# First version of a raw Bass kernel for the conditioned S5 and feed-forward block: hand-placed semaphores, split float32r matmuls, and the next block's front half interleaved with the feed-forward loop

A Trainium2 kernel in raw Bass, reviewed for correctness before it was run.

## The reference

~~~python
import numpy as np
import jax
import jax.numpy as jnp
def _softmax(x, axis=-1):
    return jax.nn.softmax(x, axis=axis)
def _gelu(x):
    return jax.nn.gelu(x, approximate=True)
def _silu(x):
    return jax.nn.silu(x)
def _sigmoid(x):
    return jax.nn.sigmoid(x)
def _layernorm(x, axis=-1, eps=1e-05):
    m = jnp.mean(x, axis=axis, keepdims=True)
    v = jnp.var(x, axis=axis, keepdims=True)
    return (x - m) / jnp.sqrt(v + eps)
def _scatter_add(tgt, idx, src, axis=0):
    return tgt.at[idx].add(src)
def _segment_sum(src, seg, n):
    return jax.ops.segment_sum(src, seg, n)
kernel_name = 'mk_cond_seq_d1_seqx_r2_1c7d14'
def setup_inputs(seed: int=0):
    np.random.seed(seed)
    _w = jnp.asarray
    def _rec_inputs():
        import jax
        import jax.numpy as jnp
        _rk = jax.random.key(seed)
        x = -0.0003929 + 0.9999 * jax.random.normal(jax.random.fold_in(_rk, 1), (4, 1024, 512), jnp.float32)
        _lenS = 1024 - jax.random.randint(jax.random.fold_in(_rk, 7), (4,), 0, max(1, 1024 // 4) + 1, jnp.int32)
        _lenS2 = 1024 - jax.random.randint(jax.random.fold_in(_rk, 8), (4,), 0, max(1, 1024 // 4) + 1, jnp.int32)
        cond_1024 = 0.00782532 + 1.00527 * jax.random.normal(jax.random.fold_in(_rk, 11), (4, 512), jnp.float32)
        return (x, cond_1024)
    x, cond_1024 = _rec_inputs()
    def _L0_cond_setup():
        import jax, jax.numpy as jnp
        import numpy as np
        B, L, D, P = (8, 1024, 512, 128)
        def _ln(x):
            m = x.mean(-1, keepdims=True)
            v = x.var(-1, keepdims=True)
            return (x - m) * jax.lax.rsqrt(v + 1e-05)
        def _s5(u, Lam_re, Lam_im, B_re, B_im, C_re, C_im, D_diag, log_step):
            Lam = Lam_re + 1j * Lam_im
            dt = jnp.exp(log_step)
            Lam_bar = jnp.exp(Lam * dt)
            Bc = B_re + 1j * B_im
            B_bar = ((Lam_bar - 1.0) / Lam)[:, None] * Bc
            Bu = jnp.einsum('bld,pd->blp', u.astype(B_bar.dtype), B_bar)
            A = jnp.broadcast_to(Lam_bar, Bu.shape)
            def binop(e1, e2):
                a1, b1 = e1
                a2, b2 = e2
                return (a1 * a2, a2 * b1 + b2)
            _, xs = jax.lax.associative_scan(binop, (A, Bu), axis=1)
            Cc = C_re + 1j * C_im
            return 2.0 * jnp.einsum('blp,dp->bld', xs, Cc).real + D_diag * u
        key = jax.random.key(seed)
        ks = jax.random.split(key, 16)
        inp = {'y': jax.random.normal(ks[0], (B, L, D), jnp.float32), 't': jax.random.normal(ks[1], (B, D), jnp.float32), 'Wm': jax.random.normal(ks[2], (D, 6 * D), jnp.float32) * 0.02, 'bm': jax.random.normal(ks[3], (6 * D,), jnp.float32) * 0.02, 'Lam_re': -0.5 * jnp.ones((P,), jnp.float32), 'Lam_im': jnp.pi * jnp.arange(P, dtype=jnp.float32), 'B_re': jax.random.normal(ks[4], (P, D), jnp.float32) / np.sqrt(D), 'B_im': jax.random.normal(ks[5], (P, D), jnp.float32) / np.sqrt(D), 'C_re': jax.random.normal(ks[6], (D, P), jnp.float32) / np.sqrt(P), 'C_im': jax.random.normal(ks[7], (D, P), jnp.float32) / np.sqrt(P), 'D_diag': jax.random.normal(ks[8], (D,), jnp.float32), 'log_step': jax.random.uniform(ks[9], (P,), jnp.float32, np.log(0.001), np.log(0.1)), 'Wc': jax.random.normal(ks[10], (D, 2 * D), jnp.float32) * 0.02, 'bc': jax.random.normal(ks[11], (2 * D,), jnp.float32) * 0.02, 'W1': jax.random.normal(ks[12], (D, 4 * D), jnp.float32) / np.sqrt(D), 'b1': jnp.zeros((4 * D,), jnp.float32), 'W2': jax.random.normal(ks[13], (4 * D, D), jnp.float32) / np.sqrt(4 * D) * 0.1, 'b2': jnp.zeros((D,), jnp.float32)}
        return inp
    _L0_cond_all = _L0_cond_setup()
    _L0_cond_in = {k: v for k, v in _L0_cond_all.items() if k in ('Wm', 'bm', 'Lam_re', 'Lam_im', 'B_re', 'B_im', 'C_re', 'C_im', 'D_diag', 'log_step', 'Wc', 'bc', 'W1', 'b1', 'W2', 'b2')}
    del _L0_cond_all
    return {'x': x, 'cond_1024': cond_1024, 'L0_cond_Wm': _L0_cond_in['Wm'], 'L0_cond_bm': _L0_cond_in['bm'], 'L0_cond_Lam_re': _L0_cond_in['Lam_re'], 'L0_cond_Lam_im': _L0_cond_in['Lam_im'], 'L0_cond_B_re': _L0_cond_in['B_re'], 'L0_cond_B_im': _L0_cond_in['B_im'], 'L0_cond_C_re': _L0_cond_in['C_re'], 'L0_cond_C_im': _L0_cond_in['C_im'], 'L0_cond_D_diag': _L0_cond_in['D_diag'], 'L0_cond_log_step': _L0_cond_in['log_step'], 'L0_cond_Wc': _L0_cond_in['Wc'], 'L0_cond_bc': _L0_cond_in['bc'], 'L0_cond_W1': _L0_cond_in['W1'], 'L0_cond_b1': _L0_cond_in['b1'], 'L0_cond_W2': _L0_cond_in['W2'], 'L0_cond_b2': _L0_cond_in['b2']}
def reference(x, cond_1024, L0_cond_Wm, L0_cond_bm, L0_cond_Lam_re, L0_cond_Lam_im, L0_cond_B_re, L0_cond_B_im, L0_cond_C_re, L0_cond_C_im, L0_cond_D_diag, L0_cond_log_step, L0_cond_Wc, L0_cond_bc, L0_cond_W1, L0_cond_b1, L0_cond_W2, L0_cond_b2):
    import jax
    import jax.numpy as jnp
    def _L0_cond_ref(y, t, Wm, bm, Lam_re, Lam_im, B_re, B_im, C_re, C_im, D_diag, log_step, Wc, bc, W1, b1, W2, b2):
        import jax, jax.numpy as jnp
        import numpy as np
        B, L, D, P = (8, 1024, 512, 128)
        def _ln(x):
            m = x.mean(-1, keepdims=True)
            v = x.var(-1, keepdims=True)
            return (x - m) * jax.lax.rsqrt(v + 1e-05)
        def _s5(u, Lam_re, Lam_im, B_re, B_im, C_re, C_im, D_diag, log_step):
            Lam = Lam_re + 1j * Lam_im
            dt = jnp.exp(log_step)
            Lam_bar = jnp.exp(Lam * dt)
            Bc = B_re + 1j * B_im
            B_bar = ((Lam_bar - 1.0) / Lam)[:, None] * Bc
            Bu = jnp.einsum('bld,pd->blp', u.astype(B_bar.dtype), B_bar)
            A = jnp.broadcast_to(Lam_bar, Bu.shape)
            def binop(e1, e2):
                a1, b1 = e1
                a2, b2 = e2
                return (a1 * a2, a2 * b1 + b2)
            _, xs = jax.lax.associative_scan(binop, (A, Bu), axis=1)
            Cc = C_re + 1j * C_im
            return 2.0 * jnp.einsum('blp,dp->bld', xs, Cc).real + D_diag * u
        mod = t @ Wm + bm
        shift_a, scale_a, gate_a, shift_ff, scale_ff, gate_ff = jnp.split(mod, 6, axis=-1)
        y_mod = _ln(y) * (1 + scale_a[:, None]) + shift_a[:, None]
        a_y = _s5(y_mod, Lam_re, Lam_im, B_re, B_im, C_re, C_im, D_diag, log_step)
        y = y + gate_a[:, None] * a_y
        cond = t @ Wc + bc
        scale_c, shift_c = jnp.split(cond, 2, axis=-1)
        y_norm = _ln(y) * (1 + scale_c[:, None]) + shift_c[:, None]
        y_mod = y_norm * (1 + scale_ff[:, None]) + shift_ff[:, None]
        h = jax.nn.gelu(y_mod @ W1 + b1)
        ff_y = h @ W2 + b2
        return y + gate_ff[:, None] * ff_y
    x = _L0_cond_ref(x, cond_1024, L0_cond_Wm, L0_cond_bm, L0_cond_Lam_re, L0_cond_Lam_im, L0_cond_B_re, L0_cond_B_im, L0_cond_C_re, L0_cond_C_im, L0_cond_D_diag, L0_cond_log_step, L0_cond_Wc, L0_cond_bc, L0_cond_W1, L0_cond_b1, L0_cond_W2, L0_cond_b2)
    return x
_drawn_inputs = setup_inputs
def setup_inputs(seed=0):
    import zlib
    import numpy as np
    out = dict(_drawn_inputs(seed))
    spreads = {'L0_cond_Lam_re': (-0.5, 0.6), 'L0_cond_b1': (0.0, 2.0), 'L0_cond_b2': (0.0, 0.1)}
    factors = {'L0_cond_Wc': 3.112, 'L0_cond_bc': 64.0}
    for name, (base, spread) in spreads.items():
        noise = np.random.default_rng([zlib.crc32(name.encode()), seed]).standard_normal(out[name].shape)
        drawn = base * np.exp(spread * noise) if base else spread * noise
        out[name] = jnp.asarray(drawn.astype(out[name].dtype))
    for name, factor in factors.items():
        out[name] = (out[name] * factor).astype(out[name].dtype)
    return out
~~~

## The kernel

A first version; none has passed the check yet.

The kernel computes the whole block for eight tiles of 512 tokens. Features lie on partitions, weights stay resident, and each B, C, W1 and W2 product is built from three float32r matmuls over high and low parts. The complex recurrence becomes two real scans, using rotation tables built on GpSimd and DVE. While the feed-forward of block n runs, PE, ACT and DVE work through the layer norm, S5 and modulation of block n+1 at chosen values of `f`, so that the tensor engine stays busy.

~~~python
from contextlib import ExitStack
import numpy as np
import concourse.bass as bass
from concourse import mybir
F32 = mybir.dt.float32
F32R = mybir.dt.float32r
I32 = mybir.dt.int32
ALU = mybir.AluOpType
ACT = mybir.ActivationFunctionType
P = 128
BATCH, LEN, D = 4, 1024, 512
STATES = 128
TOK = 512
PER_SEQ = LEN // TOK
BLOCKS = BATCH * PER_SEQ
KD = D // P
HID = 4 * D
FT = HID // P
GROUP = 4
GROUPS = FT // GROUP
LAG = 2
EPS = 1e-5
MODS = 8
FIRST_MODS = 3
A1, S1, GA, GD, A2, S2, GB, G2 = (KD * i for i in range(8))
PARAMS = 8 * KD
SM_BIAS, SM_B1, SM_B2, SM_D, SM_RE, SM_IM, SM_STEP = 0, MODS * KD, MODS * KD + FT, MODS * KD + FT + KD, \
    MODS * KD + FT + 2 * KD, MODS * KD + FT + 2 * KD + 1, MODS * KD + FT + 2 * KD + 2
SMALLS = SM_STEP + 1
COARSE, FINE = TOK // 32, 32
ANGLES = COARSE + FINE
ROUND = 1.5 * 2.0 ** 23
ROUND12 = 1.5 * 2.0 ** 11
def f32_parts(value, bits):
    parts = []
    for b in bits:
        m, e = np.frexp(value)
        part = float(np.ldexp(np.round(np.ldexp(m, b)), int(e) - b))
        parts.append(part)
        value -= part
    return parts + [float(np.float32(value))]
LN2_PARTS = f32_parts(np.log(2.0), [12])
TWO_PI_PARTS = f32_parts(2 * np.pi, [10, 10])
EXP_TERMS = [1.0 / float(np.prod(np.arange(1, k + 1))) for k in range(9)]
SIN_TERMS = [(-1.0) ** k / float(np.prod(np.arange(1, 2 * k + 2))) for k in range(7)]
COS_TERMS = [(-1.0) ** k / float(np.prod(np.arange(1, 2 * k + 1))) for k in range(8)]
RSQRT_GUESS = 0x5F3759DF
def build(nc, x_in, cond_in, small_in, mod_in, b_in, c_in, w1_in, w2_in, out):
    with ExitStack() as ctx:
        def sb(name, shape, dt=F32):
            return ctx.enter_context(nc.sbuf_tensor(name, shape, dt))
        def raw(name, shape):
            with nc.sbuf_tensor(name, shape, F32) as t:
                return t
        def sem(name):
            return ctx.enter_context(nc.semaphore(name))
        w1_raw = raw("w1_raw", [P, GROUPS, KD, TOK])
        w1_lo = sb("w1_lo", [P, GROUPS, KD, TOK], F32R)
        w1_hi = sb("w1_hi", [P, GROUPS, KD, TOK], F32R)
        mod_w = raw("mod_w", [P, MODS, KD, D])
        w2_raw = raw("w2_raw", [P, FT, D])
        w2_lo = sb("w2_lo", [P, FT, D], F32R)
        w2_hi = sb("w2_hi", [P, FT, D], F32R)
        b_raw = raw("b_raw", [P, KD, 2, STATES])
        b_lo = sb("b_lo", [P, KD, 2, STATES], F32R)
        b_hi = sb("b_hi", [P, KD, 2, STATES], F32R)
        c_raw = raw("c_raw", [P, 2, D])
        c_lo = sb("c_lo", [P, 2, D], F32R)
        c_hi = sb("c_hi", [P, 2, D], F32R)
        y = sb("y", [P, 2, KD, TOK])
        t = sb("t", [P, KD, TOK])
        u2_hi = sb("u2_hi", [P, KD, TOK], F32R)
        u2_lo = sb("u2_lo", [P, KD, TOK], F32R)
        s_hi = sb("s_hi", [P, 2, TOK], F32R)
        s_lo = sb("s_lo", [P, 2, TOK], F32R)
        h_hi = sb("h_hi", [P, 2, TOK], F32R)
        h_lo = sb("h_lo", [P, 2, TOK], F32R)
        q = sb("q", [P, 2, TOK])
        r = sb("r", [P, TOK])
        small = sb("small", [P, SMALLS])
        cond = sb("cond", [P, KD, BATCH])
        params = sb("params", [P, BATCH, PARAMS])
        front_par = sb("front_par", [P, PARAMS])
        gate_now = sb("gate_now", [P, KD])
        scratch = sb("scratch", [P, 3, KD, BATCH])
        mean_w = sb("mean_w", [P, P])
        out_c, out_s = sb("out_c", [P, TOK]), sb("out_s", [P, TOK])
        in_c, in_s = sb("in_c", [P, TOK]), sb("in_s", [P, TOK])
        state = sb("state", [P, 2])
        col = sb("col", [P, 24])
        coli = sb("coli", [P, 1], I32)
        ramp_i = sb("ramp_i", [P, ANGLES], I32)
        ang = sb("ang", [P, 6, ANGLES])
        acc = [ctx.enter_context(nc.psum_tensor(f"acc{m}", [P, TOK], F32)) for m in range(KD)]
        hid = [ctx.enter_context(nc.psum_tensor(f"hid{m}", [P, TOK], F32)) for m in range(2)]
        aux = [ctx.enter_context(nc.psum_tensor(f"aux{m}", [P, TOK], F32)) for m in range(2)]
        mod_ps = acc[0]
        small_in_sem, cond_in_sem = sem("small_loaded"), sem("cond_loaded")
        mod_loaded = [sem(f"mod_loaded{c}") for c in range(MODS)]
        b_loaded, c_loaded = sem("b_loaded"), sem("c_loaded")
        w1_loaded = [sem(f"w1_loaded{g}") for g in range(GROUPS)]
        w2_loaded = [sem(f"w2_loaded{g}") for g in range(GROUPS)]
        x_loaded = [sem(f"x_loaded{k}") for k in range(KD)]
        y_stored = [sem(f"y_stored{k}") for k in range(KD)]
        mean_w_set = sem("mean_w_set")
        mods_done = sem("mods_done")
        b_hi_done, c_hi_done, w1_hi_done, w2_hi_done = (sem(f"{n}_hi_done") for n in ("b", "c", "w1", "w2"))
        b_split, c_split, w1_split, w2_split = (sem(f"{n}_split") for n in ("b", "c", "w1", "w2"))
        table_step = sem("table_step")
        tables_pool = sem("tables_pool")
        table_dve = sem("table_dve")
        params_step = sem("params_step")
        half_sum = sem("half_sum")
        chunk_sum = sem("chunk_sum")
        mean_ready = sem("mean_ready")
        centered = sem("centered")
        squared = sem("squared")
        square_pair = sem("square_pair")
        square_sum = sem("square_sum")
        var_ready = sem("var_ready")
        newton = sem("newton")
        normed = sem("normed")
        modulated = sem("modulated")
        u1_hi_done, u1_lo_done = sem("u1_hi_done"), sem("u1_lo_done")
        skip_added = sem("skip_added")
        b_done = sem("b_done")
        rot = sem("rot")
        carried = sem("carried")
        x_hi_done, x_lo_done = sem("x_hi_done"), sem("x_lo_done")
        c_done = sem("c_done")
        y_mid = sem("y_mid")
        y_biased = sem("y_biased")
        u2_hi_done, u2_lo_done = sem("u2_hi_done"), sem("u2_lo_done")
        w1_done = sem("w1_done")
        gelu_done = sem("gelu_done")
        h_hi_done, h_lo_done = sem("h_hi_done"), sem("h_lo_done")
        w2_done = sem("w2_done")
        acc_done = sem("acc_done")
        y_out = sem("y_out")
        NEWTON = 2 + 1 + 3 * 3
        ROT = 14
        def each_block(eng, block):
            block(0, 0)
            with eng.Fori(0, (BLOCKS - 2) // 2) as i:
                block(i * 2 + 1, 1)
                block(i * 2 + 2, 0)
            block(BLOCKS - 1, 1)
        is_last = lambda n: isinstance(n, int) and n == BLOCKS - 1
        is_first = lambda n: isinstance(n, int) and n == 0
        block = ctx.enter_context(nc.Block())
        @block.sync
        def _(sp):
            sp.dma_start(small[:], small_in).then_inc(small_in_sem, 16)
            sp.dma_start(cond[:], cond_in).then_inc(cond_in_sem, 16)
            def load_x(n, s):
                for k in range(KD):
                    if not (isinstance(n, int) and n < 2):
                        sp.wait_ge(y_stored[k], n * 16 - 16)
                    sp.dma_start(y[:, s, k, :], x_in[n, :, k, :]).then_inc(x_loaded[k], 16)
            def load_mod(c):
                sp.dma_start(mod_w[:, c], mod_in[c]).then_inc(mod_loaded[c], 16)
            load_x(0, 0)
            for c in range(FIRST_MODS):
                load_mod(c)
            sp.dma_start(b_raw[:], b_in).then_inc(b_loaded, 16)
            sp.dma_start(c_raw[:], c_in).then_inc(c_loaded, 16)
            for g in range(GROUPS):
                sp.dma_start(w1_raw[:, g], w1_in[g]).then_inc(w1_loaded[g], 16)
            for c in range(FIRST_MODS, MODS):
                load_mod(c)
            load_x(1, 1)
            for g in range(GROUPS):
                sp.wait_ge(mods_done, g + 1)
                sp.dma_start(w2_raw[:, g * GROUP:(g + 1) * GROUP], w2_in[:, g * GROUP:(g + 1) * GROUP])\
                    .then_inc(w2_loaded[g], 16)
            def io(n, s):
                for k in range(KD):
                    sp.wait_ge(y_out, n * KD + k + 1)
                    sp.dma_start(out[n, :, k, :], y[:, s, k, :]).then_inc(y_stored[k], 16)
            io(0, 0)
            load_x(2, 0)
            with sp.Fori(0, (BLOCKS - 4) // 2) as i:
                for j, s in ((1, 1), (2, 0)):
                    io(i * 2 + j, s)
                    load_x(i * 2 + j + 2, s)
            io(BLOCKS - 3, 1)
            load_x(BLOCKS - 1, 1)
            io(BLOCKS - 2, 0)
            io(BLOCKS - 1, 1)
            for k in range(KD):
                sp.wait_ge(y_stored[k], 16 * BLOCKS)
        @block.gpsimd
        def _(pool):
            nc.gpsimd.memset(mean_w[:], 1.0 / D).then_inc(mean_w_set, 1)
            steps = [0]
            def then(ins):
                steps[0] += 1
                ins.then_inc(table_step, 1)
                pool.wait_ge(table_step, steps[0])
            def ts(o, a, s1, s2, op0=ALU.mult, op1=ALU.add):
                then(nc.gpsimd.tensor_scalar(o, a, s1, s2, op0, op1))
            def tt(o, a, b, op):
                then(nc.gpsimd.tensor_tensor(o, a, b, op))
            c = lambda i: col[:, i:i + 1]
            re, im, step = (small[:, i:i + 1] for i in (SM_RE, SM_IM, SM_STEP))
            then(nc.gpsimd.iota(ramp_i[:, 0:COARSE], pattern=[[FINE, COARSE]], base=0, channel_multiplier=0))
            then(nc.gpsimd.iota(ramp_i[:, COARSE:ANGLES], pattern=[[1, FINE]], base=1, channel_multiplier=0))
            j = ang[:, 0]
            then(nc.gpsimd.tensor_copy(j, ramp_i[:]))
            pool.wait_ge(small_in_sem, 16)
            def exp(o, a, k, f, p):
                ts(p, a, -87.0, 88.0, ALU.max, ALU.min)
                ts(k, p, float(np.float32(1 / np.log(2.0))), ROUND)
                ts(k, k, ROUND, None, ALU.subtract, ALU.bypass)
                for part in LN2_PARTS:
                    ts(f, k, -part, None, ALU.mult, ALU.bypass)
                    tt(p, p, f, ALU.add)
                ts(f, p, EXP_TERMS[8], EXP_TERMS[7])
                for term in EXP_TERMS[6::-1]:
                    ts(f, f, p, term)
                ts(k, k, 127.0, 2.0 ** 23, ALU.add, ALU.mult)
                then(nc.gpsimd.tensor_copy(coli[:], k))
                tt(o, f, coli[:].bitcast(F32), ALU.mult)
            dt_c, r_c, th = c(0), c(1), c(2)
            exp(dt_c, step, c(3), c(4), c(5))
            tt(c(6), re, dt_c, ALU.mult)
            exp(r_c, c(6), c(3), c(4), c(5))
            tt(th, im, dt_c, ALU.mult)
            ts(c(3), th, float(np.float32(1 / (2 * np.pi))), ROUND)
            ts(c(3), c(3), ROUND, None, ALU.subtract, ALU.bypass)
            for part in TWO_PI_PARTS:
                ts(c(4), c(3), -part, None, ALU.mult, ALU.bypass)
                tt(th, th, c(4), ALU.add)
            ts(th, th, float(np.float32(1 / (2 * np.pi))), None, ALU.mult, ALU.bypass)
            ts(c(3), th, ROUND12, None, ALU.add, ALU.bypass)
            ts(c(3), c(3), ROUND12, None, ALU.subtract, ALU.bypass)
            tt(c(4), th, c(3), ALU.subtract)
            turns, whole, half = ang[:, 1], ang[:, 2], ang[:, 1]
            ts(turns, j, c(3), None, ALU.mult, ALU.bypass)
            ts(whole, turns, ROUND, None, ALU.add, ALU.bypass)
            ts(whole, whole, ROUND, None, ALU.subtract, ALU.bypass)
            tt(turns, turns, whole, ALU.subtract)
            ts(whole, j, c(4), None, ALU.mult, ALU.bypass)
            tt(turns, turns, whole, ALU.add)
            ts(half, turns, float(np.float32(np.pi)), None, ALU.mult, ALU.bypass)
            w, sn, cs = ang[:, 2], ang[:, 3], ang[:, 4]
            tt(w, half, half, ALU.mult)
            for o, terms in ((sn, SIN_TERMS), (cs, COS_TERMS)):
                ts(o, w, terms[-1], terms[-2])
                for term in terms[-3::-1]:
                    tt(o, o, w, ALU.mult)
                    ts(o, o, term, None, ALU.add, ALU.bypass)
            tt(sn, sn, half, ALU.mult)
            tt(cs, cs, sn, ALU.mult)
            tt(sn, sn, sn, ALU.mult)
            ts(ang[:, 1], cs, 2.0, None, ALU.mult, ALU.bypass)
            ts(ang[:, 2], sn, -2.0, 1.0)
            tt(c(7), re, re, ALU.mult)
            tt(c(8), im, im, ALU.mult)
            tt(c(7), c(7), c(8), ALU.add)
            nc.gpsimd.memset(c(9), 0.0).then_inc(tables_pool, 1)
            for g in range(GROUPS):
                part = slice(g * GROUP, (g + 1) * GROUP)
                pool.wait_ge(w2_hi_done, g + 1)
                nc.gpsimd.tensor_tensor(w2_lo[:, part], w2_raw[:, part], w2_hi[:, part].bitcast(F32),
                                        ALU.subtract).then_inc(w2_split, 1)
        @block.tensor
        def _(pe):
            def product(dst, w_hi, w_lo, v_hi, v_lo, first, last):
                nc.tensor.matmul(dst, w_hi, v_hi, start=first, stop=False)
                nc.tensor.matmul(dst, w_hi, v_lo, start=False, stop=False)
                return nc.tensor.matmul(dst, w_lo, v_hi, start=False, stop=last)
            def modulation(c):
                pe.wait_ge(mod_loaded[c], 16)
                for kk in range(KD):
                    o = mod_ps[:, (c * KD + kk) * BATCH:(c * KD + kk + 1) * BATCH]
                    for k in range(KD):
                        last = nc.tensor.matmul(o, mod_w[:, c, k, kk * P:(kk + 1) * P], cond[:, k, :],
                                                start=(k == 0), stop=(k == KD - 1))
                last.then_inc(mods_done, 1)
            def mean(m, ln):
                pe.wait_ge(chunk_sum, m * 2 + ln + 1)
                nc.tensor.matmul(aux[0][:], mean_w[:], r[:], start=True, stop=True).then_inc(mean_ready, 1)
            def variance(m, ln):
                pe.wait_ge(square_sum, m * 2 + ln + 1)
                nc.tensor.matmul(aux[1][:], mean_w[:], r[:], start=True, stop=True).then_inc(var_ready, 1)
            def b_product(m, k):
                pe.wait_ge(u1_lo_done, m * KD + k + 1)
                for c in range(2):
                    last = product(aux[c][:], b_hi[:, k, c, :], b_lo[:, k, c, :], s_hi[:, k % 2, :],
                                   s_lo[:, k % 2, :], k == 0, k == KD - 1)
                last.then_inc(b_done, 1)
            def c_product(m, mm):
                if mm == 0:
                    pe.wait_ge(x_lo_done, m * 2 + 2)
                else:
                    if mm >= 2:
                        pe.wait_ge(y_mid, m * KD + mm - 1)
                for c in range(2):
                    part = slice(mm * P, (mm + 1) * P)
                    last = product(aux[mm % 2][:], c_hi[:, c, part], c_lo[:, c, part], s_hi[:, c, :],
                                   s_lo[:, c, :], c == 0, c == 1)
                last.then_inc(c_done, 1)
            def w1_product(n, f):
                if not (is_first(n) and f < 2):
                    pe.wait_ge(h_lo_done, n * FT + f - 1)
                if is_first(n) and f % GROUP == 0:
                    pe.wait_ge(w1_split, f // GROUP + 1)
                for k in range(KD):
                    if f == 0:
                        pe.wait_ge(u2_lo_done, n * KD + k + 1)
                    g, part = f // GROUP, slice(f % GROUP * P, (f % GROUP + 1) * P)
                    last = product(hid[f % 2][:], w1_hi[:, g, k, part], w1_lo[:, g, k, part], u2_hi[:, k, :],
                                   u2_lo[:, k, :], k == 0, k == KD - 1)
                last.then_inc(w1_done, 1)
            def w2_product(n, f):
                pe.wait_ge(h_lo_done, n * FT + f + 1)
                if is_first(n) and f % GROUP == 0:
                    pe.wait_ge(w2_split, f // GROUP + 1)
                for m in range(KD):
                    if f == 0 and not is_first(n):
                        pe.wait_ge(y_out, n * KD - KD + m + 1)
                    part = slice(m * P, (m + 1) * P)
                    last = product(acc[m][:], w2_hi[:, f, part], w2_lo[:, f, part], h_hi[:, f % 2, :],
                                   h_lo[:, f % 2, :], f == 0, f == FT - 1)
                    if f == FT - 1:
                        last.then_inc(acc_done, 1)
                if f < FT - 1:
                    last.then_inc(w2_done, 1)
            pe.wait_ge(mean_w_set, 1)
            mean(0, 0)
            pe.wait_ge(cond_in_sem, 16)
            for c in range(FIRST_MODS):
                modulation(c)
            variance(0, 0)
            pe.wait_ge(b_split, 1)
            for k in range(KD):
                b_product(0, k)
            for c in range(FIRST_MODS, MODS):
                modulation(c)
            pe.wait_ge(c_split, 1)
            for mm in range(KD):
                c_product(0, mm)
            mean(0, 1)
            variance(0, 1)
            def feed_forward(n, s):
                m = n + 1
                for f in range(FT):
                    w1_product(n, f)
                    if not is_last(n):
                        if f == 2:
                            mean(m, 0)
                        if f == 3:
                            variance(m, 0)
                        if f == 11:
                            mean(m, 1)
                        if f == 12:
                            variance(m, 1)
                    if f >= LAG:
                        w2_product(n, f - LAG)
                    if not is_last(n):
                        if f == 5:
                            b_product(m, 0)
                            b_product(m, 1)
                        if f == 6:
                            b_product(m, 2)
                            b_product(m, 3)
                        if f == 8:
                            c_product(m, 0)
                            c_product(m, 1)
                        if f == 9:
                            c_product(m, 2)
                            c_product(m, 3)
                for f in range(FT - LAG, FT):
                    w2_product(n, f)
            each_block(pe, feed_forward)
        @block.scalar
        def _(act):
            def copy(o, a):
                return nc.scalar.activation(o, a, ACT.Copy)
            def squares(m, ln):
                for k in range(KD):
                    act.wait_ge(centered, m * 2 * KD + ln * KD + k + 1)
                    if k == 2:
                        act.wait_ge(square_pair, m * 4 + ln * 2 + 1)
                    nc.scalar.activation(q[:, k % 2, :], t[:, k, :], ACT.Square).then_inc(squared, 1)
            def modulate(m, ln, k, a, s):
                act.wait_ge(normed, m * 2 * KD + ln * KD + k + 1)
                nc.scalar.activation(t[:, k, :], t[:, k, :], ACT.Identity, bias=front_par[:, s + k:s + k + 1],
                                     scale=front_par[:, a + k:a + k + 1]).then_inc(modulated, 1)
            def s5_input(m):
                for k in range(KD):
                    modulate(m, 0, k, A1, S1)
                    act.wait_ge(modulated, m * 2 * KD + k + 1)
                    if k >= 2:
                        act.wait_ge(b_done, m * KD + k - 1)
                    copy(s_hi[:, k % 2, :], t[:, k, :]).then_inc(u1_hi_done, 1)
            def states_hi(m, c):
                act.wait_ge(rot, m * ROT + (11 if c == 0 else ROT))
                copy(s_hi[:, c, :], t[:, 2 + c, :]).then_inc(x_hi_done, 1)
            def bias_y(m, s):
                for k in range(KD):
                    act.wait_ge(centered, m * 2 * KD + KD + k + 1)
                    nc.scalar.activation(y[:, s, k, :], y[:, s, k, :], ACT.Identity,
                                         bias=front_par[:, GB + k:GB + k + 1]).then_inc(y_biased, 1)
            def ff_input(m):
                for k in range(KD):
                    modulate(m, 1, k, A2, S2)
            def ff_input_hi(m):
                if not is_first(m):
                    act.wait_ge(w1_done, m * FT)
                for k in range(KD):
                    act.wait_ge(modulated, m * 2 * KD + KD + k + 1)
                    copy(u2_hi[:, k, :], t[:, k, :]).then_inc(u2_hi_done, 1)
            def hidden(n, f):
                act.wait_ge(w1_done, n * FT + f + 1)
                nc.scalar.activation(hid[f % 2][:], hid[f % 2][:], ACT.Gelu_apprx_tanh,
                                     bias=small[:, SM_B1 + f:SM_B1 + f + 1]).then_inc(gelu_done, 1)
                act.wait_ge(gelu_done, n * FT + f + 1)
                if f >= 2:
                    act.wait_ge(w2_done, n * (FT - 1) + f - 1)
                elif not is_first(n):
                    if f == 0:
                        act.wait_ge(w2_done, n * (FT - 1))
                    else:
                        act.wait_ge(acc_done, n * KD)
                copy(h_hi[:, f % 2, :], hid[f % 2][:]).then_inc(h_hi_done, 1)
            act.wait_ge(b_loaded, 16)
            copy(b_hi[:], b_raw[:]).then_inc(b_hi_done, 1)
            squares(0, 0)
            act.wait_ge(c_loaded, 16)
            copy(c_hi[:], c_raw[:]).then_inc(c_hi_done, 1)
            act.wait_ge(params_step, 3)
            s5_input(0)
            for g in range(GROUPS):
                act.wait_ge(w1_loaded[g], 16)
                copy(w1_hi[:, g], w1_raw[:, g]).then_inc(w1_hi_done, 1)
            for c in range(2):
                states_hi(0, c)
            squares(0, 1)
            bias_y(0, 0)
            ff_input(0)
            ff_input_hi(0)
            act.wait_ge(mods_done, MODS)
            for g in range(GROUPS):
                part = slice(g * GROUP, (g + 1) * GROUP)
                act.wait_ge(w2_loaded[g], 16)
                copy(w2_hi[:, part], w2_raw[:, part]).then_inc(w2_hi_done, 1)
            def feed_forward(n, s):
                m = n + 1
                for f in range(FT):
                    hidden(n, f)
                    if not is_last(n):
                        if f == 2:
                            squares(m, 0)
                        if f == 4:
                            s5_input(m)
                        if f == 7:
                            states_hi(m, 0)
                            states_hi(m, 1)
                        if f == 11:
                            squares(m, 1)
                            bias_y(m, 1 - s)
                        if f == 13:
                            ff_input(m)
                if not is_last(n):
                    ff_input_hi(m)
            each_block(act, feed_forward)
        @block.vector
        def _(dve):
            def tt(o, a, b, op):
                return nc.vector.tensor_tensor(o, a, b, op)
            def add(o, a, b):
                return tt(o, a, b, ALU.add)
            def sub(o, a, b):
                return tt(o, a, b, ALU.subtract)
            def mul(o, a, b):
                return tt(o, a, b, ALU.mult)
            def low(o, whole, hi):
                return sub(o, whole, hi.bitcast(F32))
            def feature_sum(m, s, ln):
                for h in range(2):
                    if ln == 0:
                        for k in (2 * h, 2 * h + 1):
                            dve.wait_ge(x_loaded[k], m * 16 + 16)
                    else:
                        dve.wait_ge(y_mid, m * KD + 2 * h + 2)
                    add(q[:, h, :], y[:, s, 2 * h, :], y[:, s, 2 * h + 1, :]).then_inc(half_sum, 1)
                dve.wait_ge(half_sum, m * 4 + ln * 2 + 2)
                add(r[:], q[:, 0, :], q[:, 1, :]).then_inc(chunk_sum, 1)
            def center(m, s, ln):
                dve.wait_ge(mean_ready, m * 2 + ln + 1)
                for k in range(KD):
                    sub(t[:, k, :], y[:, s, k, :], aux[0][:]).then_inc(centered, 1)
                for h in range(2):
                    dve.wait_ge(squared, m * 2 * KD + ln * KD + 2 * h + 2)
                    add((r[:], q[:, 0, :])[h], q[:, 0, :], q[:, 1, :]).then_inc(square_pair, 1)
                dve.wait_ge(square_pair, m * 4 + ln * 2 + 2)
                add(r[:], r[:], q[:, 0, :]).then_inc(square_sum, 1)
            def rsqrt(m, ln, part):
                v, e = q[:, 0, :], q[:, 1, :]
                at = [m * 2 * NEWTON + ln * NEWTON]
                def then(ins):
                    at[0] = at[0] + 1
                    ins.then_inc(newton, 1)
                    dve.wait_ge(newton, at[0])
                if part == 0:
                    dve.wait_ge(var_ready, m * 2 + ln + 1)
                    then(nc.vector.tensor_scalar(v, aux[1][:], EPS, None, ALU.add))
                    then(nc.vector.tensor_scalar(e.bitcast(I32), v.bitcast(I32), 1, None, ALU.logical_shift_right))
                    then(nc.vector.tensor_scalar(r[:].bitcast(I32), e.bitcast(I32), -1.0, float(RSQRT_GUESS),
                                                 ALU.mult, ALU.add))
                else:
                    at[0] = at[0] + 6
                for _ in range(1 if part == 0 else 2):
                    then(mul(e, r[:], r[:]))
                    then(nc.vector.scalar_tensor_tensor(e, e, -0.5, v, ALU.mult, ALU.mult))
                    then(nc.vector.scalar_tensor_tensor(r[:], e, 1.5, r[:], ALU.add, ALU.mult))
            def normalize(m, ln):
                for k in range(KD):
                    mul(t[:, k, :], t[:, k, :], r[:]).then_inc(normed, 1)
            def s5_input_lo(m, s):
                for k in range(KD):
                    dve.wait_ge(u1_hi_done, m * KD + k + 1)
                    low(s_lo[:, k % 2, :], t[:, k, :], s_hi[:, k % 2, :]).then_inc(u1_lo_done, 1)
                    nc.vector.scalar_tensor_tensor(y[:, s, k, :], t[:, k, :], front_par[:, GD + k:GD + k + 1],
                                                   y[:, s, k, :], ALU.mult, ALU.add).then_inc(skip_added, 1)
            def rotate_in(m):
                dve.wait_ge(b_done, m * KD + KD)
                z = [t[:, k, :] for k in range(KD)]
                mul(z[0], in_c[:], aux[0][:]).then_inc(rot, 1)
                mul(z[2], in_s[:], aux[1][:]).then_inc(rot, 1)
                mul(z[1], in_c[:], aux[1][:]).then_inc(rot, 1)
                mul(z[3], in_s[:], aux[0][:]).then_inc(rot, 1)
                dve.wait_ge(rot, m * ROT + 2)
                sub(z[0], z[0], z[2]).then_inc(rot, 1)
                dve.wait_ge(rot, m * ROT + 4)
                add(z[1], z[1], z[3]).then_inc(rot, 1)
            def recur(m, starts):
                z = [t[:, k, :] for k in range(KD)]
                if not starts:
                    dve.wait_ge(carried, m * 2)
                for c in range(2):
                    dve.wait_ge(rot, m * ROT + 5 + c)
                    nc.vector.tensor_tensor_scan(z[c], col[:, 1:2].to_broadcast([P, TOK]), z[c],
                                                 0.0 if starts else state[:, c:c + 1],
                                                 ALU.mult, ALU.add).then_inc(rot, 1)
                dve.wait_ge(rot, m * ROT + 7)
                mul(z[2], out_c[:], z[0]).then_inc(rot, 1)
                dve.wait_ge(rot, m * ROT + 8)
                mul(z[3], out_s[:], z[1]).then_inc(rot, 1)
                dve.wait_ge(rot, m * ROT + 10)
                sub(z[2], z[2], z[3]).then_inc(rot, 1)
                mul(z[3], out_s[:], z[0]).then_inc(rot, 1)
                mul(z[0], out_c[:], z[1]).then_inc(rot, 1)
                dve.wait_ge(rot, m * ROT + 13)
                nc.vector.scalar_tensor_tensor(z[3], z[3], -1.0, z[0], ALU.mult, ALU.subtract).then_inc(rot, 1)
                nc.vector.tensor_copy(state[:, 0:1], z[2][:, TOK - 1:TOK]).then_inc(carried, 1)
                dve.wait_ge(x_hi_done, m * 2 + 1)
                low(s_lo[:, 0, :], z[2], s_hi[:, 0, :]).then_inc(x_lo_done, 1)
                dve.wait_ge(rot, m * ROT + ROT)
                nc.vector.tensor_scalar(state[:, 1:2], z[3][:, TOK - 1:TOK], -1.0, None, ALU.mult)\
                    .then_inc(carried, 1)
                dve.wait_ge(x_hi_done, m * 2 + 2)
                low(s_lo[:, 1, :], z[3], s_hi[:, 1, :]).then_inc(x_lo_done, 1)
            def residual(m, s, k):
                dve.wait_ge(c_done, m * KD + k + 1)
                nc.vector.scalar_tensor_tensor(y[:, s, k, :], aux[k % 2][:], front_par[:, GA + k:GA + k + 1],
                                               y[:, s, k, :], ALU.mult, ALU.add).then_inc(y_mid, 1)
            def ff_input_lo(m):
                for k in range(KD):
                    dve.wait_ge(u2_hi_done, m * KD + k + 1)
                    low(u2_lo[:, k, :], t[:, k, :], u2_hi[:, k, :]).then_inc(u2_lo_done, 1)
            def hidden_lo(n, f):
                dve.wait_ge(h_hi_done, n * FT + f + 1)
                low(h_lo[:, f % 2, :], hid[f % 2][:], h_hi[:, f % 2, :]).then_inc(h_lo_done, 1)
            def output(n, s):
                for k in range(KD):
                    dve.wait_ge(acc_done, n * KD + k + 1)
                    dve.wait_ge(y_biased, n * KD + k + 1)
                    nc.vector.scalar_tensor_tensor(y[:, s, k, :], acc[k][:], gate_now[:, k:k + 1], y[:, s, k, :],
                                                   ALU.mult, ALU.add).then_inc(y_out, 1)
            def modulation(c, o, extra=0.0):
                ps = mod_ps[:, c * KD * BATCH:(c + 1) * KD * BATCH].rearrange("p (k b) -> p k b", b=BATCH)
                bias = small[:, SM_BIAS + c * KD:SM_BIAS + (c + 1) * KD].unsqueeze(2).to_broadcast([P, KD, BATCH])
                return nc.vector.scalar_tensor_tensor(o, ps, extra, bias, ALU.add, ALU.add)
            def wide(i):
                return small[:, i:i + KD].unsqueeze(2).to_broadcast([P, KD, BATCH])
            def par(i):
                return params[:, :, i:i + KD].rearrange("p b k -> p k b")
            feature_sum(0, 0, 0)
            center(0, 0, 0)
            dve.wait_ge(b_hi_done, 1)
            low(b_lo[:], b_raw[:], b_hi[:]).then_inc(b_split, 1)
            rsqrt(0, 0, 0)
            rsqrt(0, 0, 1)
            normalize(0, 0)
            dve.wait_ge(c_hi_done, 1)
            low(c_lo[:], c_raw[:], c_hi[:]).then_inc(c_split, 1)
            dve.wait_ge(mods_done, FIRST_MODS)
            modulation(0, par(S1))
            modulation(1, par(A1), 1.0)
            modulation(2, par(GA)).then_inc(params_step, 1)
            dve.wait_ge(params_step, 1)
            mul(par(GD), par(GA), wide(SM_D)).then_inc(params_step, 1)
            dve.wait_ge(params_step, 2)
            nc.vector.tensor_copy(front_par[:, 0:A2], params[:, 0, 0:A2]).then_inc(params_step, 1)
            dve.wait_ge(params_step, 3)
            s5_input_lo(0, 0)
            dve.wait_ge(tables_pool, 1)
            def grid(i, coarse):
                if coarse:
                    return ang[:, i, 0:COARSE].unsqueeze(2).to_broadcast([P, COARSE, FINE])
                return ang[:, i, COARSE:ANGLES].unsqueeze(1).to_broadcast([P, COARSE, FINE])
            def as_grid(o):
                return o.rearrange("p (a b) -> p a b", b=FINE)
            steps = [0]
            def then(ins):
                steps[0] += 1
                ins.then_inc(table_dve, 1)
                dve.wait_ge(table_dve, steps[0])
            def c(i):
                return col[:, i:i + 1]
            mul(as_grid(out_c[:]), grid(2, True), grid(2, False)).then_inc(table_dve, 1)
            mul(as_grid(in_c[:]), grid(1, True), grid(1, False)).then_inc(table_dve, 1)
            mul(as_grid(out_s[:]), grid(1, True), grid(2, False)).then_inc(table_dve, 1)
            mul(as_grid(in_s[:]), grid(2, True), grid(1, False)).then_inc(table_dve, 1)
            steps[0] = 4
            dve.wait_ge(table_dve, 4)
            then(sub(out_c[:], out_c[:], in_c[:]))
            then(add(out_s[:], out_s[:], in_s[:]))
            re, im = small[:, SM_RE:SM_RE + 1], small[:, SM_IM:SM_IM + 1]
            then(nc.vector.reciprocal(c(10), c(7)))
            then(nc.vector.tensor_scalar(c(11), out_c[:, 0:1], c(1), 1.0, ALU.mult, ALU.subtract))
            then(mul(c(12), out_s[:, 0:1], c(1)))
            then(mul(c(13), c(12), im))
            then(nc.vector.scalar_tensor_tensor(c(13), c(11), re, c(13), ALU.mult, ALU.add))
            then(mul(c(14), c(11), im))
            then(nc.vector.scalar_tensor_tensor(c(14), c(12), re, c(14), ALU.mult, ALU.subtract))
            then(nc.vector.tensor_scalar(c(15), c(13), c(10), 2.0, ALU.mult, ALU.mult))
            then(nc.vector.tensor_scalar(c(16), c(14), c(10), 2.0, ALU.mult, ALU.mult))
            then(nc.vector.tensor_scalar(in_c[:], out_s[:], c(16), None, ALU.mult))
            then(nc.vector.scalar_tensor_tensor(in_c[:], out_c[:], c(15), in_c[:], ALU.mult, ALU.add))
            then(nc.vector.tensor_scalar(in_s[:], out_s[:], c(15), None, ALU.mult))
            then(nc.vector.scalar_tensor_tensor(in_s[:], out_c[:], c(16), in_s[:], ALU.mult, ALU.subtract))
            rotate_in(0)
            recur(0, True)
            for k in range(KD):
                residual(0, 0, k)
            feature_sum(0, 0, 1)
            for g in range(GROUPS):
                dve.wait_ge(w1_hi_done, g + 1)
                low(w1_lo[:, g], w1_raw[:, g], w1_hi[:, g]).then_inc(w1_split, 1)
            dve.wait_ge(mods_done, MODS)
            f1, s0, sh = (scratch[:, i] for i in range(3))
            modulation(4, f1, 1.0)
            modulation(6, par(A2), 1.0)
            modulation(7, s0)
            modulation(3, sh)
            modulation(5, par(G2)).then_inc(params_step, 1)
            dve.wait_ge(params_step, 4)
            mul(par(A2), par(A2), f1)
            mul(s0, s0, f1)
            mul(par(GB), par(G2), wide(SM_B2)).then_inc(params_step, 1)
            dve.wait_ge(params_step, 5)
            add(par(S2), s0, sh).then_inc(params_step, 1)
            dve.wait_ge(params_step, 6)
            nc.vector.tensor_copy(front_par[:, A2:PARAMS], params[:, 0, A2:PARAMS])
            nc.vector.tensor_copy(gate_now[:], params[:, 0, G2:G2 + KD]).then_inc(params_step, 1)
            center(0, 0, 1)
            rsqrt(0, 1, 0)
            rsqrt(0, 1, 1)
            normalize(0, 1)
            ff_input_lo(0)
            def feed_forward(n, s):
                m, ms = n + 1, 1 - s
                for f in range(FT):
                    hidden_lo(n, f)
                    if is_last(n):
                        continue
                    if f == 1:
                        if ms == 0:
                            seq = m // 2 if isinstance(m, int) else None
                            load_params(m, seq)
                        feature_sum(m, ms, 0)
                    if f == 2:
                        center(m, ms, 0)
                    if f == 3:
                        rsqrt(m, 0, 0)
                    if f == 4:
                        rsqrt(m, 0, 1)
                        normalize(m, 0)
                    if f == 5:
                        s5_input_lo(m, ms)
                        rotate_in(m)
                    if f == 7:
                        recur(m, ms == 0)
                    if f == 8:
                        residual(m, ms, 0)
                        residual(m, ms, 1)
                    if f == 9:
                        residual(m, ms, 2)
                        residual(m, ms, 3)
                        feature_sum(m, ms, 1)
                    if f == 11:
                        center(m, ms, 1)
                    if f == 12:
                        rsqrt(m, 1, 0)
                    if f == 13:
                        rsqrt(m, 1, 1)
                        normalize(m, 1)
                if not is_last(n):
                    ff_input_lo(m)
                output(n, s)
            def load_params(m, seq):
                nc.vector.tensor_copy(front_par[:], params[:, bass.ds(seq_of[0], 1), :].rearrange("p o c -> p (o c)"))\
                    .then_inc(params_step, 1)
            seq_of = [None]
            feed_forward(0, 0)
            with dve.Fori(0, (BLOCKS - 2) // 2) as i:
                seq_of[0] = i + 1
                feed_forward(i * 2 + 1, 1)
                nc.vector.tensor_copy(gate_now[:], params[:, bass.ds(i + 1, 1), G2:G2 + KD]
                                      .rearrange("p o c -> p (o c)")).then_inc(params_step, 1)
                dve.wait_ge(params_step, i * 2 + 9)
                feed_forward(i * 2 + 2, 0)
            feed_forward(BLOCKS - 1, 1)
def kernel(x, cond_1024, L0_cond_Wm, L0_cond_bm, L0_cond_Lam_re, L0_cond_Lam_im, L0_cond_B_re, L0_cond_B_im,
           L0_cond_C_re, L0_cond_C_im, L0_cond_D_diag, L0_cond_log_step, L0_cond_Wc, L0_cond_bc, L0_cond_W1,
           L0_cond_b1, L0_cond_W2, L0_cond_b2):
    import concourse.bacc as _bacc
    from concourse.bass_utils import run_bass_kernel_spmd as _run
    def rows(a, last):
        return np.asarray(a).reshape(-1, P, last).transpose(1, 0, 2)
    def cols(a):
        return np.asarray(a).reshape(-1, P).T
    x_blocks = np.asarray(x).reshape(BATCH, PER_SEQ, TOK, KD, P).transpose(0, 1, 4, 3, 2)
    wm = np.asarray(L0_cond_Wm).reshape(KD, P, 6, D).transpose(2, 1, 0, 3)
    wc = np.asarray(L0_cond_Wc).reshape(KD, P, 2, D).transpose(2, 1, 0, 3)
    arrays = {
        "h_x": x_blocks.reshape(BLOCKS, P, KD, TOK),
        "h_cond": rows(np.asarray(cond_1024).T, BATCH),
        "h_small": np.concatenate([cols(L0_cond_bm), cols(L0_cond_bc), cols(L0_cond_b1), cols(L0_cond_b2),
                                    cols(L0_cond_D_diag), cols(L0_cond_Lam_re), cols(L0_cond_Lam_im),
                                    cols(L0_cond_log_step)], axis=1),
        "h_mod": np.concatenate([wm, wc], axis=0),
        "h_b": np.stack([rows(np.asarray(L0_cond_B_re).T, P), rows(np.asarray(L0_cond_B_im).T, P)], axis=2),
        "h_c": np.stack([np.asarray(L0_cond_C_re).T, np.asarray(L0_cond_C_im).T], axis=1),
        "h_w1": np.asarray(L0_cond_W1).reshape(KD, P, GROUPS, TOK).transpose(2, 1, 0, 3),
        "h_w2": rows(L0_cond_W2, D),
    }
    arrays = {k: np.ascontiguousarray(a) for k, a in arrays.items()}
    nc = _bacc.Bacc("TRN2", target_bir_lowering=False, num_devices=1, dynamic_dma_scratch_size=1024)
    args = [nc.dram_tensor(k, a.shape, F32, kind="ExternalInput").ap() for k, a in arrays.items()]
    out = nc.dram_tensor("out_y", (BLOCKS, P, KD, TOK), F32, kind="ExternalOutput").ap()
    build(nc, *args, out)
    got = _run(nc, [arrays], core_ids=[0]).results[0]["out_y"]
    y = np.asarray(got).reshape(BATCH, PER_SEQ, P, KD, TOK).transpose(0, 1, 4, 3, 2)
    return np.ascontiguousarray(y.reshape(BATCH, LEN, D))
~~~

## The check

The check is the build for the chip, then a run in the instruction-level simulator with its race detector on. The run must end, and the outputs must be finite and agree with the reference within bounds. The ways it can end:

A. it passes
B. a data race: two accesses to the same memory (SBUF, PSUM or DRAM) that nothing orders, a PSUM bank conflict among them
C. a semaphore race: a wait that different increments can meet, or an increment or clear that is not ordered with a wait and can change what the wait sees
D. deadlock or hang: instructions wait on each other for ever, whether the build finds the cycle, the simulator stops, or the run times out
E. NaN or inf turns up in an output or on the way
F. wrong values: finite, but they differ from the reference by more than the check allows
G. a read of memory that was never written or still holds another tile's data, or an access out of bounds
H. the build refuses the kernel: no space, an operand or instruction that the hardware rules do not allow, or a check of the builder such as low-precision accumulation
I. the chip stops the program with an error

## The review, before the run

**Interleave of the front half with the feed-forward loop (least trusted).** Take n = 0, m = 1, with 5 increments on `h_hi_done` after ACT's `hidden(0, 4)`.
- ACT at `f == 4` runs `s5_input(1)` before `hidden(0, 5)`. At k = 2 it meets `act.wait_ge(b_done, m * KD + k - 1)`, which needs 5. The prologue left 4, so it needs `b_product(1, 0)`.
- PE runs `b_product(1, 0)` at `f == 5`, behind `pe.wait_ge(u1_lo_done, m * KD + k + 1)`, which also needs 5. The prologue gave 4, so it needs the first step of `s5_input_lo(1)`.
- DVE runs `s5_input_lo(m, ms)` at `f == 5`, after `hidden_lo(n, f)`. That waits `h_hi_done` for 6, which comes from ACT's `hidden(0, 5)`.
- ACT therefore waits on PE, PE on DVE and DVE on ACT. `s_hi` has two slots and `s5_input` needs four, so k = 2 cannot pass without the consumer. No other call issues `s5_input_lo(1)`. The prologue escapes because DVE calls `s5_input_lo(0, 0)` with no `hidden_lo` in front.

**Loads with weak ordering, reached earlier.**
- `small` is waited for only by Pool (`pool.wait_ge(small_in_sem, 16)`). DVE reads it in `modulation(0, par(S1))` and `wide(SM_D)` before `dve.wait_ge(tables_pool, 1)`. Its `mods_done` wait carries `cond_in_sem` but not `small_in_sem`. Between that DMA and the read stand SP queue order and waits on later SP DMAs such as `cond`, and the Trainium skill (DMA: Bandwidth & Descriptors) says queue order by itself does not establish completion.
- `load_x(0, 0)` and `load_x(1, 1)` both add 16 to `x_loaded[k]` with no wait between them, while DVE waits for 16. Increments of the second load could help meet that wait. Later loads are safe: `load_x(n+2)` follows the store of block n, which follows DVE's wait on x of n+1.
- A detector that does not take one queue as FIFO could report either of these before the cycle.

**Aliased buffers: safe.** `raw` frees its space, so `w1_raw`/`w1_lo` and `w2_raw`/`w2_lo` share bytes, and `mod_w` lies under `w2_lo` and `w2_hi`. Group g of `w2_raw` is 8 KiB, exactly chunk g of `mod_w`, and SP waits `mods_done, g + 1`. ACT writes `w2_hi` after `mods_done, MODS`.

**PSUM: safe.** There are eight banks. `mod_ps` is `acc[0]`. Modulations 3 to 7 follow `b_product(0, k)`, whose `u1_lo_done` follows DVE's reads of chunks 0 to 2. `aux` reuse is covered by `u1_lo_done`, `x_lo_done`, `y_mid` and `chunk_sum`. `hid[f % 2]` is reused after `h_lo_done` reaches `n * FT + f - 1`.

**Counts: consistent.** `rot` has 14 per block, `newton` 24, `square_pair` 4 and `w2_done` 15. `params_step` reaches 7, then 8 + 2i and 9 + 2i, which meets `i * 2 + 9`. Block 0's steps for `f` up to 4 close: `mean`, `variance` and `w2_product` depend on earlier DVE steps, and `w2_product` also on Pool's `w2_split`.

**t, q, r, y: safe.** `normalize` follows all four squares, `center` follows the `u2_hi_done` waits, and `bias_y` follows `centered`.

**Space and shapes: plausible.** The total is about 217 KiB of 224 KiB, with the DMA scratch cut to 1 KiB. The host transposes match the tiles, and about 73 semaphores are used.

**Numerics: sound on reading.** The rsqrt has three Newton steps, the factor 2 is folded into the input rotation, and the imaginary state is negated consistently.

A 1%, B 22%, C 19%, D 47%, E 1%, F 2%, G 2%, H 5%, I 1%.
Forecast: D

## The result

The version failed with a semaphore race.

~~~text
SemaphoreRace: SP (I-72) increments semaphore 120:x_loaded0 from 16 to 32 and is not ordered after DVE (I-3528)'s wait for it >= 16, which can be met by SP (I-54) (incremented it to 16) and also by this update: on hardware the wait may pass after either.
~~~

## The repair

A later version passed the same check. Against the failing version:

~~~diff
--- before.py
+++ after.py
@@ -100,7 +100,7 @@
         b_loaded, c_loaded = sem("b_loaded"), sem("c_loaded")
         w1_loaded = [sem(f"w1_loaded{g}") for g in range(GROUPS)]
         w2_loaded = [sem(f"w2_loaded{g}") for g in range(GROUPS)]
-        x_loaded = [sem(f"x_loaded{k}") for k in range(KD)]
+        x_loaded = [[sem(f"x_loaded{s}_{k}") for k in range(KD)] for s in range(2)]
         y_stored = [sem(f"y_stored{k}") for k in range(KD)]
         mean_w_set = sem("mean_w_set")
         mods_done = sem("mods_done")
@@ -156,7 +156,7 @@
                 for k in range(KD):
                     if not (isinstance(n, int) and n < 2):
                         sp.wait_ge(y_stored[k], n * 16 - 16)
-                    sp.dma_start(y[:, s, k, :], x_in[n, :, k, :]).then_inc(x_loaded[k], 16)
+                    sp.dma_start(y[:, s, k, :], x_in[n, :, k, :]).then_inc(x_loaded[s][k], 16)
             def load_mod(c):
                 sp.dma_start(mod_w[:, c], mod_in[c]).then_inc(mod_loaded[c], 16)
             load_x(0, 0)
@@ -388,16 +388,16 @@
                 act.wait_ge(normed, m * 2 * KD + ln * KD + k + 1)
                 nc.scalar.activation(t[:, k, :], t[:, k, :], ACT.Identity, bias=front_par[:, s + k:s + k + 1],
                                      scale=front_par[:, a + k:a + k + 1]).then_inc(modulated, 1)
-            def s5_input(m):
-                for k in range(KD):
+            def s5_input(m, chunks):
+                for k in chunks:
                     modulate(m, 0, k, A1, S1)
                     act.wait_ge(modulated, m * 2 * KD + k + 1)
                     if k >= 2:
                         act.wait_ge(b_done, m * KD + k - 1)
                     copy(s_hi[:, k % 2, :], t[:, k, :]).then_inc(u1_hi_done, 1)
             def states_hi(m, c):
-                act.wait_ge(rot, m * ROT + (11 if c == 0 else ROT))
-                copy(s_hi[:, c, :], t[:, 2 + c, :]).then_inc(x_hi_done, 1)
+                act.wait_ge(rot, m * ROT + (ROT - 1 if c == 0 else ROT))
+                copy(s_hi[:, c, :], t[:, 2, :] if c == 0 else q[:, 0, :]).then_inc(x_hi_done, 1)
             def bias_y(m, s):
                 for k in range(KD):
                     act.wait_ge(centered, m * 2 * KD + KD + k + 1)
@@ -431,7 +431,7 @@
             act.wait_ge(c_loaded, 16)
             copy(c_hi[:], c_raw[:]).then_inc(c_hi_done, 1)
             act.wait_ge(params_step, 3)
-            s5_input(0)
+            s5_input(0, range(KD))
             for g in range(GROUPS):
                 act.wait_ge(w1_loaded[g], 16)
                 copy(w1_hi[:, g], w1_raw[:, g]).then_inc(w1_hi_done, 1)
@@ -454,7 +454,9 @@
                         if f == 2:
                             squares(m, 0)
                         if f == 4:
-                            s5_input(m)
+                            s5_input(m, (0, 1))
+                        if f == 5:
+                            s5_input(m, (2, 3))
                         if f == 7:
                             states_hi(m, 0)
                             states_hi(m, 1)
@@ -482,7 +484,7 @@
                 for h in range(2):
                     if ln == 0:
                         for k in (2 * h, 2 * h + 1):
-                            dve.wait_ge(x_loaded[k], m * 16 + 16)
+                            dve.wait_ge(x_loaded[s][k], (m - s) * 8 + 16)
                     else:
                         dve.wait_ge(y_mid, m * KD + 2 * h + 2)
                     add(q[:, h, :], y[:, s, 2 * h, :], y[:, s, 2 * h + 1, :]).then_inc(half_sum, 1)
@@ -527,6 +529,7 @@
                                                    y[:, s, k, :], ALU.mult, ALU.add).then_inc(skip_added, 1)
             def rotate_in(m):
                 dve.wait_ge(b_done, m * KD + KD)
+                dve.wait_ge(skip_added, m * KD + KD)
                 z = [t[:, k, :] for k in range(KD)]
                 mul(z[0], in_c[:], aux[0][:]).then_inc(rot, 1)
                 mul(z[2], in_s[:], aux[1][:]).then_inc(rot, 1)
@@ -547,22 +550,24 @@
                                                  ALU.mult, ALU.add).then_inc(rot, 1)
                 dve.wait_ge(rot, m * ROT + 7)
                 mul(z[2], out_c[:], z[0]).then_inc(rot, 1)
+                mul(q[:, 0, :], out_s[:], z[0]).then_inc(rot, 1)
                 dve.wait_ge(rot, m * ROT + 8)
                 mul(z[3], out_s[:], z[1]).then_inc(rot, 1)
-                dve.wait_ge(rot, m * ROT + 10)
+                mul(q[:, 1, :], out_c[:], z[1]).then_inc(rot, 1)
+                dve.wait_ge(rot, m * ROT + 11)
                 sub(z[2], z[2], z[3]).then_inc(rot, 1)
-                mul(z[3], out_s[:], z[0]).then_inc(rot, 1)
-                mul(z[0], out_c[:], z[1]).then_inc(rot, 1)
+                dve.wait_ge(rot, m * ROT + 12)
+                nc.vector.scalar_tensor_tensor(q[:, 0, :], q[:, 0, :], -1.0, q[:, 1, :], ALU.mult, ALU.subtract)\
+                    .then_inc(rot, 1)
                 dve.wait_ge(rot, m * ROT + 13)
-                nc.vector.scalar_tensor_tensor(z[3], z[3], -1.0, z[0], ALU.mult, ALU.subtract).then_inc(rot, 1)
                 nc.vector.tensor_copy(state[:, 0:1], z[2][:, TOK - 1:TOK]).then_inc(carried, 1)
                 dve.wait_ge(x_hi_done, m * 2 + 1)
                 low(s_lo[:, 0, :], z[2], s_hi[:, 0, :]).then_inc(x_lo_done, 1)
                 dve.wait_ge(rot, m * ROT + ROT)
-                nc.vector.tensor_scalar(state[:, 1:2], z[3][:, TOK - 1:TOK], -1.0, None, ALU.mult)\
+                nc.vector.tensor_scalar(state[:, 1:2], q[:, 0, TOK - 1:TOK], -1.0, None, ALU.mult)\
                     .then_inc(carried, 1)
                 dve.wait_ge(x_hi_done, m * 2 + 2)
-                low(s_lo[:, 1, :], z[3], s_hi[:, 1, :]).then_inc(x_lo_done, 1)
+                low(s_lo[:, 1, :], q[:, 0, :], s_hi[:, 1, :]).then_inc(x_lo_done, 1)
             def residual(m, s, k):
                 dve.wait_ge(c_done, m * KD + k + 1)
                 nc.vector.scalar_tensor_tensor(y[:, s, k, :], aux[k % 2][:], front_par[:, GA + k:GA + k + 1],
@@ -692,6 +697,7 @@
                         normalize(m, 0)
                     if f == 5:
                         s5_input_lo(m, ms)
+                    if f == 6:
                         rotate_in(m)
                     if f == 7:
                         recur(m, ms == 0)
@@ -720,6 +726,7 @@
             with dve.Fori(0, (BLOCKS - 2) // 2) as i:
                 seq_of[0] = i + 1
                 feed_forward(i * 2 + 1, 1)
+                dve.wait_ge(y_out, i * (2 * KD) + 2 * KD)
                 nc.vector.tensor_copy(gate_now[:], params[:, bass.ds(i + 1, 1), G2:G2 + KD]
                                       .rearrange("p o c -> p (o c)")).then_inc(params_step, 1)
                 dve.wait_ge(params_step, i * 2 + 9)
~~~

## Which parts matter

Each of these was run through the same check:

- only the part of the repair at lines 550 to 565 (from `dve.wait_ge(rot, m * ROT + 8)`) of the failing version: failed with a semaphore race, as before
- only the part of the repair at lines 695 to 723 (from `rotate_in(m)`) of the failing version: failed with a semaphore race, as before
- the repair without its part at lines 550 to 565 (from `dve.wait_ge(rot, m * ROT + 8)`) of the failing version: failed with a data race ("RaceCondition: Single-core race (core 0) / WRITE(t) without proper synchronization with prior op READ(t) which is DVE instruction #71, but this WRITE is only synchronized with DVE instructions through #70. / Prior Instruction I-3655 : DVE TensorTensor wait:S[rot]>=10 out=[dt.float32@t_set+1024:[[2048, 128], [1, 512]]] in=[dt.float32@t_set+1024:[[2048, 128], [1, 512]], dt.float32@t_set+1536:[[2048, 128], [1, 512]]] op=AluOpType.subtract  update:S[rot]++1")
- the repair without its part at lines 695 to 723 (from `rotate_in(m)`) of the failing version: failed with a data race ("RaceCondition: Single-core race (core 0) / WRITE(gate_now) without proper synchronization with prior op READ(gate_now) which is DVE instruction #337, but this WRITE is only synchronized with DVE instructions through #332. / Prior Instruction I-4300 : DVE TensorScalarPtr wait:S[y_biased]>=R[DVE_tmp_4296] out=[dt.float32@y_set+2048:[[4096, 128], [1, 512]]] in=[dt.float32@acc0_set:[[512, 128], [1, 512]], dt.float32@gate_now_set:[[4, 128], [1, 1]], dt.float32@y_set+2048:[[4096, 128], [1, 512]]] op0=AluOpType.mult reverse0=False op1=AluOpType.add reverse1=Fal")

## Why

**The fault.** Each `x_loaded[k]` is one semaphore for both slots of `y`: `sp.dma_start(y[:, s, k, :], x_in[n, :, k, :]).then_inc(x_loaded[k], 16)`. For `n` below 2 the guard `if not (isinstance(n, int) and n < 2)` skips the wait on `y_stored`. SP therefore issues `load_x(0, 0)` and later `load_x(1, 1)` with no wait anywhere between them.

DVE's first wait is `dve.wait_ge(x_loaded[k], m * 16 + 16)` with m = 0, which is 16.

**The message.** From `load_x(0, 0)` at k = 0 to `load_x(1, 1)` at k = 0 there are 4 x loads, 3 mod loads, b, c, 4 w1 loads and 5 mod loads. That is 18 DMAs, and 54 + 18 = 72. I-54 is thus block 0's first x load and I-72 is block 1's. I-72 takes the count from 16 to 32, and nothing makes it follow DVE's wait for 16, so either load's increments can meet that wait.

Later loads do not race this way. `load_x(2, 0)` waits for block 0's store, which follows `output(0, 0)`, which follows DVE's wait for 32 on block 1.

**What removes it.** `x_loaded[s][k]` with the wait `(m - s) * 8 + 16` gives each slot its own count: 16 for m = 0 and m = 1, 32 for m = 2 and m = 3. Within a slot the next load follows the store of the block that used it, so one load is in flight per semaphore. This is a cure.

The runs agree. Either of the two other parts alone leaves the semaphore race as before. Both runs that keep the `x_loaded` change, each leaving one other part out, no longer report it. The `x_loaded` change by itself was not run.

**Other faults that the repair removes.**
- Without the `recur` part, a data race on `t` appears. DVE #71, by count in code order, is block 0's `sub(z[2], z[2], z[3])`. The next instruction, `mul(z[3], out_s[:], z[0])`, overwrites `z[3]` behind a wait for only 10 `rot` increments, which are #61 to #70. The repair puts those products in `q` and changes the waits. The changed source in `states_hi` belongs to this.
- Without the part from `rotate_in(m)`, a data race on `gate_now` appears. By count, #337 is `output(1, 1)` at k = 0, in trip i = 0. The copy into `gate_now` comes four instructions later with no wait for it. The added wait is `i * (2 * KD) + 2 * KD`, which is 8 there: all `y_out` increments of blocks 0 and 1.

The same part also moves `rotate_in` to `f == 6`. By reading it is not needed for order: `b_product(m, 2)` and `(m, 3)` need only `hidden_lo` up to f = 4 and `s5_input_lo`, which precedes `rotate_in`.

**Not settled by any run.** The split of `s5_input` breaks a cycle that reading shows. On ACT, the k = 2 wait for `b_done` 5 stands before `hidden(0, 5)`. On DVE, `hidden_lo(0, 5)` stands before `s5_input_lo(1)`. ACT waits for PE's `b_product(1, 0)`, which waits for `u1_lo_done` 5 from `s5_input_lo(1)`, which stands behind a wait for `hidden(0, 5)`. The repair without this split was not run.

The new wait on `skip_added` covers a skip addition that may still be reading `t` when `rotate_in` overwrites it. It was not isolated either.

## On a chip

Yes, it could do harm: the Trainium skill's DMA page says that when two DMAs in flight share a semaphore, early engine completions of the later one can fill the count for the earlier, and it reports stale partitions measured on trn2 in one test program. Here `feature_sum` for block 0 could read part of `y` before its load has landed. With 17 DMAs queued between the two loads, how often that would happen is not shown.

## The review in hindsight

The review named the exact cause, "both add 16 to `x_loaded[k]` with no wait between them, while DVE waits for 16", but chose deadlock. It made the race conditional: "A detector that does not take one queue as FIFO could report either of these before the cycle." The DMA page it cited a few lines earlier says that queue order does not establish completion, and that page's rule about two DMAs sharing a semaphore fits this case directly. SP issues both loads with no wait in the prologue, so the race lies ahead of anything in block 0's loop at `f == 4`. In a simulated run that order puts C before D.

The cycle it described holds up by reading, and the repair splits `s5_input` just there, but no run reached it.

"**t, q, r, y: safe**" was wrong. Inside `recur`, `mul(z[3], out_s[:], z[0])` follows `sub(z[2], z[2], z[3])` with no wait for the `sub`, and a run reports that race. The review also never examined `gate_now`, which the loop rewrites straight after `output` reads it.

Its doubt about `small` was not borne out by the check: the later version passes with that code unchanged. That shows what the check accepts, not that a chip orders that read.

## What to carry to other kernels

Give each DMA slot that can be in flight its own semaphore where a wait names the count of only one of them. In a double-buffered prologue, look for two loads issued with no wait between them that raise the same count. Check overwrites of operands on one engine too: a write after an earlier instruction's read needs a wait or an explicit drain that covers that instruction, and a run here failed for want of it. When several faults are found, order them by when they occur, since each run here reported only one fault.
